# A change to a kernel

A Trainium2 kernel in raw Bass. Each change is traced through the code before it is run; then its result is given, and at the end why.

## The inputs

The reference program's inputs, by name, type and shape:

~~~text
L0_attn_x: float32 [2, 1024, 256]
L0_attn_norm_w: float32 [256]
L0_attn_norm_b: float32 [256]
L0_attn_x_proj_w: float32 [256, 256]
L0_attn_dt_proj_w: float32 [256, 128]
L0_attn_dt_proj_b: float32 [256]
L0_attn_A_log: float32 [256, 64]
L0_attn_D_param: float32 [256]
L0_attn_out_proj_w: float32 [256, 256]
L0_ffn_gate_w: float32 [64, 256]
L0_ffn_gate_bias: float32 [64]
L0_ffn_w_up_shared: float32 [256, 512]
L0_ffn_w_down_shared: float32 [512, 256]
L0_ffn_w1_experts: float32 [64, 256, 128]
L0_ffn_w2_experts: float32 [64, 128, 256]
~~~

## The kernel

This version passes the check below. Parts that the changes do not touch are left out, as marked.

~~~python
import numpy as np
import concourse.bass as bass
from concourse import mybir
from contextlib import ExitStack
P = 128
T = 2048
NBATCH = 2
L = T // NBATCH
D = 256
N = 64
RANK = 128
PERIOD = 64
EXPERTS, TOPK, GROUPS, TOPG = 64, 6, 8, 4
INTER, SHARED = 128, 512
SCALE = 2.5
EPS = 1e-5
BIG = 1e30
TT = T // P
BLK = 8
CH = D // BLK
PAIRS = CH // 2
SL = NBATCH * PAIRS
GRP = 8
PRE = 1
NPRE = PRE * SL
LATE = (BLK - 1) * SL + 7
COMB = 9
MBUF = 3
NPAIR = 80
SLOTS = SL // 2 * (BLK - 1 - PRE)
REST = 8
FIRST = 2
DEFER = 0
NMT = 2 * NPAIR
NXT = NMT
DLEAD, GLEAD, ULEAD = 2, 4, 3
SUB = 4
NPK = 4
NGS = 4
GSLEAD = 8
YPART = {1: (0, 6), 3: (6, 11), 5: (11, 16)}
assert LATE == (BLK - 1) * SL + GSLEAD - 1 and NMT >= (T * TOPK + EXPERTS * (P - 1)) // P
PARTS = 3
ROWS = PARTS * 2 * SUB
RING = 12
def state_space_and_experts(nc, x, xprojT, dtT, vecs, A_l, outT, gateT, gbias, w_up, w_down, w_exp, out):
    f32, bf16 = mybir.dt.float32, mybir.dt.bfloat16
    i32, u32 = mybir.dt.int32, mybir.dt.uint32
    ALU, ACT, AX = mybir.AluOpType, mybir.ActivationFunctionType, mybir.AxisListType
    ctx = ExitStack()
    with ctx:
        def sb(name, shape, dt=f32):
            return ctx.enter_context(nc.sbuf_tensor(name, shape, dt))
        def sem(name):
            return ctx.enter_context(nc.semaphore(name))
        pk_d = nc.dram_tensor("pk_d", (NBATCH * D // (2 * SUB), P, 512), bf16, kind="Internal").ap()
        xg_d = nc.dram_tensor("xg_d", (NXT * P, D), f32, kind="Internal").ap()
        xs_d = nc.dram_tensor("xs_d", (T, D), f32, kind="Internal").ap()
        yg_d = nc.dram_tensor("yg_d", (NMT * P, D), f32, kind="Internal").ap()
        g_d = nc.dram_tensor("g_d", (D, NBATCH, L), f32, kind="Internal").ap()
        ys_d = nc.dram_tensor("ys_d", (D, NBATCH, L), f32, kind="Internal").ap()
        map_d = nc.dram_tensor("map_d", (2 * P, 1), u32, kind="Internal").ap()
        X = sb("X", [P, TT, D])
        XN = sb("XN", [P, TT, D])
        xnT = sb("xnT", [P, 2, T])
        vec = sb("vec", [P, 2, 4])
        wn = sb("wn", [P, TT, TOPK])
        slot = sb("slot", [P, TOPK, TT], i32)
        emap = sb("emap", [1, 2 * P], u32)
        ident = sb("ident", [P, P])
# ... lines 71 to 73 left out
        CB = sb("CB", [P, NBATCH, PERIOD, 32])
        H = sb("H", [P, 2 * GRP, L])
        U = sb("U", [P, 4, L])
        GS = sb("GS", [P, 2, L])
        PK = sb("PK", [P, NPK, 512], bf16)
        sel = sb("sel", [P, SUB, P], bf16)
        YS = sb("YS", [P, 2, P])
        XG = sb("XG", [P, MBUF, 2, D])
        WE = sb("WE", [P, MBUF, 2, 2 * INTER + D])
        W1 = WE[:, :, :, 0:2 * INTER].rearrange("p a u (k i) -> p a u k i", k=2)
        W2 = WE[:, :, :, 2 * INTER:]
        XT = sb("XT", [P, 2, 2, P])
        RL = sb("RL", [P, 2, P])
        AS = sb("AS", [P, 2, P])
        YO = sb("YO", [P, MBUF, 2, D])
        ps = ctx.enter_context(nc.psum_tensor("ps", [P, 8, 512], f32))
# ... lines 90 to 101 left out
        prt = [flat(H[:, 9:10, :]), YO[:, 0:2, :, :].rearrange("p m u d -> p (m u d)").bitcast(bf16)
               .rearrange("p (a t) -> p a t", t=L)]
        gslot = [X[:, 4 * n:4 * n + 4, :].rearrange("p a d -> p (a d)") for n in range(NGS)]
        wup = WE[:, 0, :, :]
        wdn = WE[:, 1, :, :].rearrange("p u (k m) -> p (u k) m", k=2)
        hid = [WE[:, 2, 0, :], WE[:, 2, 1, :], XG[:, 0, :, :].rearrange("p u d -> p (u d)"),
               XG[:, 1, :, :].rearrange("p u d -> p (u d)")]
        shared_out = [RL[:, :, :].rearrange("p u t -> p (u t)"), AS[:, :, :].rearrange("p u t -> p (u t)"),
                      XG[:, 2, 0, :], XG[:, 2, 1, :]]
        wo = sb("wo", [P, 2, D])
        dwo = sb("dwo", [P, 2, D])
        yT = X[:, :, :].rearrange("p a d -> p (a d)").rearrange("p (h b t) -> p h b t", h=2, b=NBATCH)
        sc = U[:, 2, :]
        scb = U[:, 0, :]
        ra = U[:, 1, :]
        rb = H[:, 7, :]
        OH = [H[:, 8 + k // 2, k % 2 * 512:(k % 2 + 1) * 512].bitcast(bf16) for k in range(TOPK)]
        pos = H[:, 11, :]
        tot = H[:, 12, :]
# ... lines 121 to 142 left out
        x_again = sem("x_again")
# ... lines 144 to 149 left out
        consts = sem("consts")
# ... lines 151 to 186 left out
        slots_ready = sem("slots_ready")
# ... lines 188 to 205 left out
        moe_out = sem("moe_out")
        dwo_ready = sem("dwo_ready")
        y_turned = sem("y_turned")
        up_mm = sem("up_mm")
        up_relu = sem("up_relu")
        up_sq = sem("up_sq")
        fin_mm = sem("fin_mm")
        fin_free = sem("fin_free")
        comb = sem("comb")
        out_ready = sem("out_ready")
        s_acur = [sem(f"decay_rates_loaded{b}") for b in range(2)]
        s_pk = [sem(f"parts_loaded{n}") for n in range(NPK)]
        s_gs = [sem(f"g_rows_loaded{n}") for n in range(NGS)]
        g_stored = sem("g_stored")
        g_copied = sem("g_copied")
        ga_bcast = sem("ga_bcast")
        s_we = [sem(f"experts_loaded{b}") for b in range(MBUF)]
        sel_ready = sem("sel_ready")
        s_ys = [sem(f"y_stored{b}") for b in range(2)]
        s_mx = [sem(f"moe_loaded{b}") for b in range(MBUF)]
        s_mo = [sem(f"moe_stored{b}") for b in range(MBUF)]
        s_y = [sem(f"y_{k}_loaded") for k in ("first_half", "second_half", "last_block", "last_groups")]
        s_g = [sem(f"rows_gathered{b}") for b in range(RING)]
        s_os = [sem(f"out_stored{b}") for b in range(2)]
        def row(n):
            return WE[:, n % RING // 4, n % 4 // 2, n % 2 * D:(n % 2 + 1) * D]
        def at_least_0(value):
            return max(value, 0) if isinstance(value, int) else value
        def vector_tile(i):
            return i < NPRE or i >= LATE or i % 4 == 3
        def on_gpsimd(it, c):
            return not vector_tile(it * SL + c) if isinstance(it, int) else c % 4 != 3
        def by_gpsimd(it, c):
            if isinstance(it, int):
                return sum(not vector_tile(i) for i in range(it * SL + c))
            return (it - PRE) * (SL // 4 * 3) + c // 4 * 3 + min(c % 4, 3)
        def by_vector(it, c):
            if isinstance(it, int):
                return sum(vector_tile(i) for i in range(it * SL + c))
            return NPRE + (it - PRE) * (SL // 4) + c // 4
        def by_dma(it, c):
            if isinstance(it, int):
                return sum(not vector_tile(i) and i % 2 == 0 for i in range(it * SL + c))
            return (it - PRE) * (SL // 2) + (c + 1) // 2
        def by_act(it, c):
            if isinstance(it, int):
                return sum(not vector_tile(i) and i % 4 == 1 for i in range(it * SL + c))
            return (it - PRE) * (SL // 4) + (c + 2) // 4
        def dma_slot(c):
            return c // 2 % NGS
        def act_slot(c):
            return c // 4 % 2
        def g_rows_dma(it, c):
            return on_gpsimd(it, c) and c % 2 == 0
        def g_copy_act(it, c):
            return on_gpsimd(it, c) and c % 4 == 1
        def two_g(it, c):
            return isinstance(it, int) and (it * SL + c < NPRE or it * SL + c >= LATE)
        def half_g(it, c):
            return not two_g(it, c) and not on_gpsimd(it, c)
        def a_tile(c):
            return ps[:, 2 * (c % 2):2 * (c % 2) + 2, :].rearrange("p a c -> p (a c)")
        def copy_step(i, k):
            return {(NPRE + 1, 0): 28, (NPRE + 1, 1): 29, (NPRE + 5, 0): 30}.get((i, k), i - 8 + 2 * k)
        def copies(it, s):
            n = it * SL + s if isinstance(it, int) else 3 * SL + s
            return [(k, i - n + s) for i in range(n, n + 10) for k in range(2)
                    if NPRE <= i < LATE and i % 4 == 1 and copy_step(i, k) == n]
        def beyond(it, c):
            return isinstance(it, int) and it * SL + c >= BLK * SL
        PAIR_SLOT = [n for n in range(FIRST, SLOTS - 2) if (n - FIRST) % REST != REST - 1][:NPAIR]
        assert len(PAIR_SLOT) == NPAIR
        def pair_in(n):
            return PAIR_SLOT.index(n) if n in PAIR_SLOT else None
        def pairs_until(n):
            return sum(a <= n for a in PAIR_SLOT)
        block = ctx.enter_context(nc.Block())
        JOBS = ([(kind, 2 * g + h, who) for g in range(4) for kind, who in (("xn2T", "dve"), ("xnT", "act")) for h in range(2)]
                + [("dpre", q, "act") for q in range(3)] + [("dt", q, "dve") for q in range(2)]
                + [("dpre", 3, "act")] + [("dt", q, "dve") for q in range(2, 4)]
                + [("logit", q, "act") for q in range(2)] + [("B", q, "act") for q in range(4)]
                + [("C", q, "dve") for q in range(2)]
                + [("prefix", q, "act") for q in range(4)] + [("dt", q, "dve") for q in range(4, 8)])
        JN = {(k, q): n for n, (k, q, _) in enumerate(JOBS)}
        def bank_user(n):
            return n - 8 if n < 36 else n - 4
        def job_bank(n):
            return n % 8 if n < 36 else n - 36
        assert JN["prefix", 0] == 32 and JN["dt", 4] == 36 and [job_bank(JN["B", q]) for q in (2, 3)] == [4, 5]
        SH_FIRST, SH_LAST = 12, 26
        def shared_bank(step):
            return 4 + step % 2 if step < SH_LAST else 6
        def evac_no(n):
            return sum(1 for _, _, c in JOBS[:n + 1] if c == JOBS[n][2])
        @block.sync
        def _(sp):
# ... lines 302 to 316 left out
            def store_zeros(first, last):
                for c in range(first, last):
                    sp.dma_start(zr[:, 8 * c:8 * c + 8, :], zeros).then_inc(zeros_stored, 16)
# ... lines 320 to 325 left out
            def load_rates(block_no, b):
                sp.dma_start(Acur[:, b, :], Aneg[:, bass.ds(block_no * PAIRS, PAIRS)]).then_inc(s_acur[b], 16)
            def load_sub(block_no, q):
                sub = q // (PAIRS // SUB) * (D // (2 * SUB)) + q % (PAIRS // SUB)
                sp.dma_start(PK[:, q % NPK, :],
                             pk_d[bass.ds(block_no * (PAIRS // SUB) + sub, 1)].rearrange("s (c r) t -> (s r) c t", r=16))\
                    .then_inc(s_pk[q % NPK], 16)
            def load_g(block_no, c):
                b, pair = c // PAIRS % NBATCH, c % PAIRS
                for d2 in (1, 0):
                    sp.dma_start(gslot[dma_slot(c)][d2 * N:(d2 + 1) * N, :],
                                 g_d[bass.ds(block_no * CH + 2 * pair + d2, 1), b, :].broadcast_to((N, L)))\
                        .then_inc(s_gs[dma_slot(c)], 16)
            def store_parts(q, kind, split):
                h, b = q // 2, q % 2
                sp.wait_ge(split, q + 1)
                for a in range(PARTS):
                    src = prt[q % 2][:, kind, :] if a == 2 else prt3[q % 2][:, 2 * kind + a, :]
                    dst = pk_d.rearrange("s (c k f a) t -> (s c) k f a t", k=2, f=2, a=4)
                    c0 = b * D + h * P
                    sp.dma_start(dst[c0:c0 + P, kind, :, a], src.rearrange("p (f t) -> p f t", f=2))\
                        .then_inc(parts_stored, 16)
                if kind == 1:
                    sp.dma_start(g_d[h * P:(h + 1) * P, b, :], l_t[q % 2]).then_inc(g_stored, 16)
# ... lines 350 to 373 left out
            def load_inputs(p):
                sp.dma_start(XG[:, p % MBUF, :, :],
                             xg_d[p * 2 * P:(p + 1) * 2 * P, :].rearrange("(u p) d -> p u d", p=P))\
                    .then_inc(s_mx[p % MBUF], 16)
            def experts_of(p):
                return [sp.value_load(emap[0:1, bass.ds(p * 2 + u, 1)], min_val=0, max_val=EXPERTS - 1)
                        for u in range(2)]
            def load_weights(es, p):
                for u in range(2):
                    sp.dma_start(WE[:, p % MBUF, u, :],
                                 w_exp[bass.ds(es[u], 1)].rearrange("e p n -> (e p) n")).then_inc(s_we[p % MBUF], 16)
            def store_group(F, blk, s):
                par = s // GRP % 2
                sp.wait_ge(y_evac, F + 1)
                b, half = (s // PAIRS), (s // GRP) % 2
                for d2 in range(2):
                    dst = ys_d.rearrange("(k w g q) b (r c) -> k w b q r g c", k=BLK, w=2, q=2, r=PERIOD)
                    dst = dst[bass.ds(blk, 1), half, b, d2].rearrange("k r g c -> (k r) g c")
                    src = YS[d2:P - 1 + d2:2, par, :].rearrange("r (g c) -> r g c", g=GRP)
                    sp.dma_start(dst, src).then_inc(s_ys[par], 16)
            def body(it, moe):
                for s in range(SL):
                    if it == 0 and s == 20:
                        sp.wait_ge(sh_ready, TT)
                        sp.dma_start(xs_d.rearrange("(k p) d -> p k d", p=P), X[:, :, :]).then_inc(xs_stored, 16)
                    if it == PRE and s == 2 * FIRST - 4:
                        sp.wait_ge(scattered, 16 * TT * TOPK)
                        for p in range(MBUF):
                            load_inputs(p)
                            load_weights(experts_of(p), p)
                    if s % PAIRS == 0:
                        if not beyond(it, s + PAIRS):
                            sp.wait_ge(scan_done, it * SL + s)
                            load_rates(it + s // PAIRS, 1 - s // PAIRS)
                    if s % SUB == 0:
                        q = s // SUB + NPK - 1
                        if not beyond(it, q * SUB):
                            sp.wait_ge(dt_bcast, it * SL + (q - NPK + 1) * SUB + 1)
                            load_sub(it + q // (SL // SUB), q % (SL // SUB))
                    c = s + GSLEAD
                    if not beyond(it, c) and g_rows_dma(it, c):
                        n = by_gpsimd(it, c - 2 * NGS)
                        sp.wait_ge(xs_stored, 16)
                        if not isinstance(n, int) or it * SL + c - 2 * NGS >= NPRE:
                            sp.wait_ge(u_pool, n + 3)
                        load_g(it + c // SL, c % SL)
                    if s % GRP == GRP - 1:
                        F = it * 4 + s // GRP - 1
                        if not (isinstance(F, int) and F < 0):
                            ps_, pblk = ((s - GRP), it) if s >= GRP else (s - GRP + SL, it - 1)
                            store_group(F, pblk, ps_)
                    if it == BLK - 1 and s == 2 * GRP - 1:
                        sp.wait_ge(u_pool, by_gpsimd(BLK, 0) + 2)
                        for par in range(2):
                            sp.wait_ge(s_ys[par], 32 * ((BLK - 1) * 2))
                        sp.dma_start(yT[:, 0, :, :], ys_d[0:P, :, :]).then_inc(s_y[0], 16)
                        sp.dma_start(yT[0:P - CH, 1, :, :], ys_d[P:D - CH, :, :]).then_inc(s_y[1], 16)
                    if it == BLK - 1 and s == 26:
                        for par in range(2):
                            sp.wait_ge(s_ys[par], 32 * (BLK * 2 - 1))
                        sp.dma_start(yT[P - CH:, 1, 0, :], ys_d[D - CH:D, 0, :]).then_inc(s_y[2], 16)
                    if moe and s % 2 == 1:
                        n = (it - PRE) * (SL // 2) + s // 2
                        done, taken = pair_in(n - 2), pair_in(n)
                        if done is not None and done + MBUF < NPAIR:
                            es = experts_of(done + MBUF)
                            sp.wait_ge(moe_L2, done + 2)
                            load_weights(es, done + MBUF)
                        if taken is not None and taken + MBUF < NPAIR:
                            sp.wait_ge(moe_T, taken + 1)
                            load_inputs(taken + MBUF)
                        if done is not None:
                            sp.wait_ge(moe_out, done + 3)
                            sp.dma_start(yg_d[done * 2 * P:(done + 1) * 2 * P, :].rearrange("(u p) d -> p u d", p=P),
                                         YO[:, done % MBUF, :, :]).then_inc(s_mo[done % MBUF], 16)
# ... lines 449 to 469 left out
        def _(pool):
            nc.gpsimd.memset(CB[:, :, :, :], 0.0).then_inc(zero_set, 1)
            nc.gpsimd.memset(ident[:, :], 0.0).then_inc(pchain, 1)
            nc.gpsimd.memset(sel[:, :, :], 0.0).then_inc(pchain, 1)
            pool.wait_ge(pchain, 1)
            nc.gpsimd.affine_select(out=ident[:, :], in_=ident[:, :], compare_op=ALU.not_equal, fill=1.0,
                                    base=0, pattern=[[-1, P]], channel_multiplier=1).then_inc(consts, 1)
            nc.gpsimd.memset(tri, 1.0).then_inc(pchain, 1)
            nc.gpsimd.memset(ltri, 1.0).then_inc(pchain, 1)
            nc.gpsimd.memset(onesb, 1.0).then_inc(consts, 1)
            nc.gpsimd.memset(YS[:, 0, 0:1], 0.0).then_inc(u_pool, 2)
            nc.gpsimd.memset(YS[:, 0, 1:2], 0.0).then_inc(moe_L2, 1)
            nc.gpsimd.memset(YS[:, 0, 2:3], 0.0).then_inc(moe_out, 2)
            for par in range(MBUF):
                nc.gpsimd.memset(YS[:, 0, 3 + par:4 + par], 0.0).then_inc(s_mo[par], 16)
            nc.gpsimd.iota(iota_e, pattern=[[1, EXPERTS]], base=0, channel_multiplier=0,
                           allow_small_or_imprecise_dtypes=True).then_inc(consts, 1)
            nc.gpsimd.iota(pid, pattern=[[P, 2]], base=0, channel_multiplier=1,
                           allow_small_or_imprecise_dtypes=True).then_inc(consts, 1)
            pool.wait_ge(pchain, 4)
            tv = tri.rearrange("p (g h) -> p g h", g=GROUPS)
            nc.gpsimd.affine_select(out=tv, in_=tv, compare_op=ALU.is_gt, fill=0.0, base=0,
                                    pattern=[[1, GROUPS], [-1, GROUPS]], channel_multiplier=0)\
                .then_inc(consts, 1)
            nc.gpsimd.affine_select(out=ltri, in_=ltri, compare_op=ALU.is_gt, fill=0.0, base=0,
                                    pattern=[[1, P]], channel_multiplier=-1).then_inc(consts, 1)
            pool.wait_ge(consts, 6)
            for a in range(PARTS):
                for g in range(4):
                    pool.wait_ge(sel_ready, 4 * a + g)
                    v = sel[32 * g:32 * g + 32, :, :].rearrange("p j (h n) -> p j h n", h=2)
                    nc.gpsimd.affine_select(out=v, in_=v, compare_op=ALU.not_equal, fill=1.0, base=-2 * SUB * a,
                                            pattern=[[-2, SUB], [-1, 2], [0, N]], channel_multiplier=1)\
                        .then_inc(sel_ready, 1)
            pool.wait_ge(sel_ready, 4 * PARTS)
            def scatter(n):
                k, t = n // TT, n % TT
                pool.indirect_dma_start(xg_d, bass.IndirectOffsetOnAxis(ap=slot[:, k, t:t + 1].bitcast(u32), axis=0),
                                        XN[:, t, :], None).then_inc(scattered, 16)
            def body(it):
                for s in range(SL):
                    c = s + GLEAD
                    if not beyond(it, c) and on_gpsimd(it, c):
                        rows = gslot[dma_slot(c)] if g_rows_dma(it, c) else GS[:, act_slot(c), :]
                        if g_rows_dma(it, c):
                            pool.wait_ge(s_gs[dma_slot(c)], (by_dma(it, c) - dma_slot(c)) * 32 // NGS + 32)
                        else:
                            pool.wait_ge(g_copied, 2 * by_act(it, c) + 2)
                        pool.wait_ge(scan_done, it * SL + c - 3)
                        b = c // PAIRS % NBATCH
                        nc.gpsimd.tensor_tensor(U[:, c % 4, :], rows, B2[:, b * L:(b + 1) * L],
                                                ALU.mult).then_inc(u_pool, 1)
                    i = it * SL + c - NPRE
                    if 0 <= i < 4 * (DEFER // 3) and i % 4 != 2:
                        scatter(TT * TOPK - DEFER + i // 4 * 3 + min(i % 4, 2))
            def g_split(q, stage):
                h, b = q // 2, q % 2
                if stage == 0:
                    pool.wait_ge(dt_done, q + 1)
                    nc.gpsimd.tensor_tensor(l_t[b], z_t[b], xn2T[:, h, b * L:(b + 1) * L], ALU.mult).then_inc(g_done, 1)
                elif stage == 1:
                    pool.wait_ge(first_g, q + 1)
                    nc.gpsimd.tensor_tensor(u_t[b], l_t[b], prt3[b][:, 2, :], ALU.subtract).then_inc(rest_g, 1)
                else:
                    pool.wait_ge(second_g, q + 1)
                    nc.gpsimd.tensor_tensor(prt[b][:, 1, :], u_t[b], prt3[b][:, 3, :], ALU.subtract).then_inc(split_g, 1)
            def weight(k):
                pool.wait_ge(oh_ready, k + 1)
                if k >= 2:
                    pool.wait_ge(wn_summed, k - 1)
                nc.gpsimd.tensor_tensor(weighted[k % 2], OH[k], sc, ALU.mult).then_inc(oh_sc, 1)
            def position(k):
                pool.wait_ge(pos_ready, 1)
                pool.wait_ge(wn_summed, TOPK)
                nc.gpsimd.tensor_tensor(weighted[k // 2], OH[k], pos, ALU.mult).then_inc(oh_pos, 1)
            def add_shared(first, last):
                for t in range(first, last):
                    pool.wait_ge(sh_copied, t + 1)
                    nc.gpsimd.tensor_tensor(X[:, t, :], shared_out[t % 4], X[:, t, :], ALU.add).then_inc(sh_ready, 1)
            for stage in range(3):
# ... lines 550 to 556 left out
            add_shared(4, 8)
            pool.wait_ge(slots_ready, 1)
            pool.wait_ge(zeros_stored, 16 * (NXT // 8 + 4))
            for n in range(8):
                scatter(n)
# ... lines 562 to 567 left out
                scatter(n)
            add_shared(12, TT)
            for n in range(44, TT * TOPK - DEFER):
                scatter(n)
            for it in range(PRE):
                body(it)
            for it in range(PRE, BLK - 1):
                body(it)
            body(BLK - 1)
            for par in range(MBUF):
                pool.wait_ge(s_mo[par], 16 + 16 * len(range(par, NPAIR, MBUF)))
            for t in range(TT):
                for k in range(TOPK):
                    n = t * TOPK + k
                    pool.wait_ge(comb, at_least_0(n - RING + 1))
                    pool.indirect_dma_start(row(n), None, yg_d,
                                            bass.IndirectOffsetOnAxis(ap=slot[:, k, t:t + 1].bitcast(u32), axis=0))\
                        .then_inc(s_g[n % RING], 16)
        @block.scalar
        def _(act):
            act.wait_ge(stats_ready, 1)
            nc.scalar.activation(rstd[:, :, :], rtmp[:, :, :], ACT.Sqrt).then_inc(sqrt_ready, 1)
            for t in range(TT):
                act.wait_ge(xn_ready, t + 1)
                nc.scalar.activation(XN2[:, t, :], XN[:, t, :], ACT.Copy, scale=rstd[:, 1, t:t + 1]).then_inc(xn2_ready, 1)
            for q in range(8):
                act.wait_ge(job_done, JN["xnT", q] + 1)
# ... lines 595 to 597 left out
            for q in range(4):
                n = JN["dpre", q]
                act.wait_ge(job_done, n + 1)
                nc.scalar.copy(dpre[:, 512 * q:512 * q + 512], ps[:, job_bank(n), :]).then_inc(act_evac, 1)
            def log_of_one_plus(q):
                act.wait_ge(exp_ready, q + 1)
                if q >= 2:
                    act.wait_ge(g_stored, 16 * 2)
                nc.scalar.activation(l_t[q % 2], e_t[q % 2], ACT.Ln, bias=1.0).then_inc(ln_ready, 1)
            def exp_of(q):
                act.wait_ge(z_ready, q + 1)
                nc.scalar.activation(e_t[q % 2], e_t[q % 2], ACT.Exp).then_inc(exp_ready, 1)
            def first_part(q, kind):
                act.wait_ge(g_done if kind else dt_done, q + 1)
                if q >= 2:
                    act.wait_ge(parts_stored, 16 * 12)
                nc.scalar.copy(prt3[q % 2][:, 2 * kind, :], l_t[q % 2] if kind else z_t[q % 2])\
                    .then_inc(first_g if kind else first_t, 1)
            def second_part(q, kind):
                act.wait_ge(rest_g if kind else rest_t, q + 1)
                nc.scalar.copy(prt3[q % 2][:, 2 * kind + 1, :], u_t[q % 2] if kind else e_t[q % 2])\
                    .then_inc(second_g if kind else second_t, 1)
# ... lines 620 to 643 left out
            for h in range(2):
                nc.scalar.activation(dwo[:, h, :], wo[:, h, :], ACT.Copy, scale=vec[:, h, 3:4]).then_inc(dwo_ready, 1)
            def shared_steps(first, last):
                for s in range(first, last):
# ... lines 648 to 655 left out
                    else:
                        t = 4 * q + i - 4
                        act.wait_ge(sh_mm, t + 1)
                        act.wait_ge(sh_ready, at_least_0(t - 3))
                        nc.scalar.copy(shared_out[t % 4], bank[:, 0:D]).then_inc(sh_copied, 1)
            shared_steps(0, SH_FIRST)
            for q in range(4):
                n = JN["prefix", q]
                act.wait_ge(job_done, n + 1)
                dst = pos if q < 2 else tot
                nc.scalar.copy(dst[:, 512 * (q % 2):512 * (q % 2) + 512], ps[:, job_bank(n), :]).then_inc(act_evac, 1)
            shared_steps(SH_FIRST, 20)
            exp_of(2)
# ... lines 669 to 685 left out
            def decay(it, c):
                b, pair = c // PAIRS % NBATCH, c % PAIRS
                if pair == 0:
                    act.wait_ge(s_acur[b], (it + c // SL + 1) * 16)
                act.wait_ge(dt_bcast, it * SL + c + 1)
                nc.scalar.activation(a_tile(c), a_tile(c), ACT.Exp, scale=Acur[:, b, pair:pair + 1]).then_inc(a_ready, 1)
            def turn(h, b, first, last):
                yv = yT[:, h, b, :].rearrange("p (r c) -> p c r", r=PERIOD)[:, first:last, :]
                zv = xnT[:, h, b * L:(b + 1) * L].rearrange("p (c r) -> p c r", r=PERIOD)[:, first:last, :]
                nc.scalar.copy(zv, yv).then_inc(y_turned, 1)
            def evac_group(F, par):
                if isinstance(F, int) and F < 0:
                    return
                act.wait_ge(y_filled, F + 1)
                act.wait_ge(s_ys[par], at_least_0((F - par) * 16))
                nc.scalar.copy(YS[:, par, :], ps[:, 7, 0:P]).then_inc(y_evac, 1)
            def body(it, moe):
                for s in range(SL):
                    if not beyond(it, s + DLEAD):
                        decay(it, s + DLEAD)
                    if it == 0 and s % 2 == 1 and SH_LAST + s // 2 < 2 * TT:
                        shared_steps(SH_LAST + s // 2, SH_LAST + s // 2 + 1)
                    i = s // 2
                    n = (it - PRE) * (SL // 2) + i
                    done, middle, taken = ((pair_in(n - k) if moe and s % 2 == 0 else None) for k in (2, 1, 0))
                    if done is not None:
                        outputs(done)
                    if middle is not None:
                        m = middle + 1
                        act.wait_ge(moe_L1, m)
                        nc.scalar.activation(RL[:, :, :], ps[:, 4, 0:2 * P].rearrange("p (u t) -> p u t", u=2), ACT.Relu)\
                            .then_inc(moe_relu, 1)
                        act.wait_ge(moe_relu, m)
                        act.wait_ge(moe_L2, m)
                        nc.scalar.activation(AS[:, :, :], RL[:, :, :], ACT.Square).then_inc(moe_sq, 1)
                    if taken is not None:
                        act.wait_ge(moe_T, taken + 1)
                        nc.scalar.copy(XT[:, :, :, :].rearrange("p u k t -> p (u k t)"), ps[:, 6, :]).then_inc(moe_xT, 1)
                    for k, c in copies(it, s):
                        act.wait_ge(ga_bcast, 2 * by_act(it, c) + k + 1)
                        if k == 0 and not (isinstance(it, int) and it * SL + c - 8 < NPRE):
                            act.wait_ge(u_pool, by_gpsimd(it, c - 8) + 3)
                        nc.scalar.copy(GS[:, act_slot(c), 512 * k:512 * k + 512], ps[:, 5, :]).then_inc(g_copied, 1)
                    if it == BLK - 1 and s in (20, 21):
                        if s == 20:
                            act.wait_ge(s_y[0], 16)
                        turn(0, s - 20, 0, PERIOD // 4)
                    if it == BLK - 1 and s == SL - 1:
                        act.wait_ge(s_y[1], 16)
                        act.wait_ge(s_y[2], 16)
                        turn(1, 0, 0, PERIOD // 4)
                    if s % GRP == 5:
                        evac_group(it * 4 + s // GRP - 1, (s // GRP - 1) % 2)
            def outputs(p):
                act.wait_ge(moe_L2, p + 2)
                act.wait_ge(s_mo[p % MBUF], p // MBUF * 16 + 16)
                nc.scalar.copy(YO[:, p % MBUF, :, :].rearrange("p u d -> p (u d)"), ps[:, 6, :]).then_inc(moe_out, 1)
            for c in range(DLEAD):
                decay(0, c)
            for it in range(PRE):
                body(it, False)
            for it in range(PRE, BLK - 1):
                body(it, True)
            body(BLK - 1, False)
            evac_group(BLK * 4 - 1, 1)
            act.wait_ge(s_y[3], 32)
            for c in (0, 8):
                turn(1, 1, c, c + 8)
        @block.vector
        def _(dve):
            count = [0]
            def link(ins):
                count[0] += 1
                ins.then_inc(chain, 1)
                dve.wait_ge(chain, count[0])
            V = nc.vector
# ... lines 762 to 772 left out
            link(V.tensor_tensor(nwt[:, 0, :], nwt[:, 0, :], mv[:, :, 1], ALU.mult))
            V.tensor_scalar(rtmp[:, 1, :], nwt[:, 0, :], EPS, None, ALU.add).then_inc(stats_ready, 1)
            dve.wait_ge(sqrt_ready, 1)
            link(V.reciprocal(rstd[:, :, :], rstd[:, :, :]))
# ... lines 777 to 916 left out
            def summed(k, src):
                return V.tensor_reduce(rc[:, 256 + 16 * k:272 + 16 * k], t64(src), AX.X, ALU.add)
# ... lines 919 to 925 left out
            V.tensor_copy(slot[:, :, :], rc[:, 256:256 + 96].rearrange("p (k t) -> p k t", k=TOPK))\
                .then_inc(slots_ready, 1)
            dve.wait_ge(zeros_stored, 16 * (NXT // 8 + 4))
            for b in range(2):
# ... lines 930 to 934 left out
                V.tensor_copy(cv[N:P, :, 1:512:34], cp[N:P, :, :]).then_inc(dve_evac, 1)
            dve.wait_ge(slots_ready, 1)
            steps_of_two(1)
            dve.wait_ge(split_t, 4)
            dve.wait_ge(g_done, 4)
            def product(it, c, k):
                b = c // PAIRS % NBATCH
                if two_g(it, c):
                    dve.wait_ge(g_bcast, 2 * by_vector(it, c) + 2)
                    V.tensor_tensor(U[:, c % 4, :].rearrange("p (a c) -> p a c", a=2), ps[:, 4:6, :],
                                    B2[:, b * L:(b + 1) * L].rearrange("p (a c) -> p a c", a=2), ALU.mult)\
                        .then_inc(g_used, 2)
                else:
                    dve.wait_ge(g_bcast, 2 * by_vector(it, c) + k + 1)
                    V.tensor_tensor(U[:, c % 4, 512 * k:512 * k + 512], ps[:, 4, :],
                                    B2[:, b * L + 512 * k:b * L + 512 * k + 512], ALU.mult).then_inc(g_used, 1)
            def scan(it, s):
# ... lines 952 to 955 left out
                if s % GRP == 0:
                    dve.wait_ge(y_filled, at_least_0(it * 4 + s // GRP - 1))
                if on_gpsimd(it, s):
                    dve.wait_ge(u_pool, by_gpsimd(it, s) + 3)
# ... lines 960 to 962 left out
                V.tensor_tensor_scan(H[:, (s // GRP % 2) * GRP + s % GRP, :],
                                     a_tile(s), U[:, s % 4, :], 0.0, ALU.mult, ALU.add).then_inc(scan_done, 1)
            def body(it, moe):
                for s in range(SL):
                    scan(it, s)
                    if not beyond(it, s + 1) and half_g(it, s + 1):
                        product(it, s + 1, 1)
                    if not beyond(it, s + ULEAD) and not on_gpsimd(it, s + ULEAD):
                        product(it, s + ULEAD, 0)
                    if isinstance(it, int) and it == BLK - 1 and s >= COMB:
                        for n in range(TT * TOPK * (s - COMB) // (SL - COMB), TT * TOPK * (s - COMB + 1) // (SL - COMB)):
                            combine(n)
            def combine(n):
                t, k = n // TOPK, n % TOPK
                dve.wait_ge(s_g[n % RING], 16 * (n // RING + 1))
                if n:
                    dve.wait_ge(comb, n)
                else:
                    dve.wait_ge(x_again, 16)
                V.scalar_tensor_tensor(XN[:, t, :], row(n), wn[:, t, k:k + 1], XN[:, t, :], ALU.mult, ALU.add)\
                    .then_inc(comb, 1)
            for c in range(ULEAD):
                product(0, c, 0)
            for it in range(PRE):
                body(it, False)
            for it in range(PRE, BLK - 1):
                body(it, True)
            body(BLK - 1, False)
            dve.wait_ge(comb, TT * TOPK)
            for t in range(TT):
                dve.wait_ge(fin_mm, t + 1)
                V.tensor_tensor(XN[:, t, :], ps[:, t % 7, 0:D], XN[:, t, :], ALU.add)\
                    .then_inc(out_ready, 1)
        @block.tensor
        def _(pe):
            mm = nc.tensor.matmul
            def shared_step(s):
                q, i = s // 8, s % 8
                o = ps[:, shared_bank(s), :]
                if s > SH_LAST:
                    if i <= 4:
                        pe.wait_ge(up_sq, 4 * q + i)
                    else:
                        pe.wait_ge(sh_copied, 4 * q + i - 4)
                elif i < 2:
                    pe.wait_ge(sh_copied, at_least_0(4 * q - 2 + i + 1))
                elif i < 6:
                    pe.wait_ge(up_sq, 4 * q + i - 1)
                else:
                    pe.wait_ge(sh_copied, 4 * q + i - 5)
                if i < 4:
                    for k in range(2):
                        ins = nc.tensor.matmul(o, wup[:, k, i * P:(i + 1) * P], xnT[:, k, 512 * q:512 * q + 512],
                                               start=(k == 0), stop=(k == 1))
                    ins.then_inc(up_mm, 1)
                else:
                    pe.wait_ge(up_sq, 4 * q + 4)
                    for k in range(4):
                        nc.tensor.matmul(o[:, 0:D], hid[k][:, (i - 4) * P:(i - 3) * P], wdn[:, k, :],
                                         start=(k == 0), stop=False)
                    t = 4 * q + i - 4
                    pe.wait_ge(dwo_ready, 2)
                    for h in range(2):
                        ins = nc.tensor.matmul(o[:, 0:D], xnT[:, h, t * P:(t + 1) * P], dwo[:, h, :],
                                               start=False, stop=(h == 1))
                    ins.then_inc(sh_mm, 1)
            for n, (kind, q, _) in enumerate(JOBS):
# ... lines 1030 to 1040 left out
                if kind in ("xnT", "xn2T"):
                    if n == 0:
                        pe.wait_ge(consts, 1)
                    src = XN if kind == "xnT" else XN2
                    h, g4 = q % 2, q // 2
# ... lines 1046 to 1085 left out
            def y_rows(F, s, first, last):
                b = s // PAIRS
                hb = H[:, (s // GRP % 2) * GRP:(s // GRP % 2) * GRP + GRP, :]\
                    .rearrange("p g (c r) -> p g c r", r=PERIOD)
                if first == 0:
                    pe.wait_ge(scan_done, (F + 1) * GRP)
                    pe.wait_ge(y_evac, F)
                for i in range(first, last):
                    for j in range(4):
                        o = ps[32 * j:32 * j + 32, 7, 0:P].rearrange("p (g c) -> p g c", g=GRP)
                        ins = mm(o, CB[:, b, 16 * j + i, :], hb[:, :, :, 16 * j + i], start=(i == 0), stop=(i == 15))
                if last == 16:
                    ins.then_inc(y_filled, 1)
            def parts_for(it, c):
                q = c // SUB
                pe.wait_ge(s_pk[q % NPK], (it * (SL // SUB // NPK) + q // NPK + 1) * 16)
            def spread(g, c, bank):
                return mm(ps[:, bank, :], sel[32 * g:32 * g + ROWS, c % SUB, :],
                          PK[32 * g:32 * g + ROWS, c // SUB % NPK, :], start=True, stop=True)
            def bcast_dt(it, c):
                parts_for(it, c)
                pe.wait_ge(scan_done, at_least_0(it * SL + c - 1))
                spread(0, c, 2 * (c % 2))
                spread(1, c, 2 * (c % 2) + 1).then_inc(dt_bcast, 1)
            def bcast_g(it, c, k):
                v = by_vector(it, c)
                parts_for(it, c)
                if two_g(it, c):
                    pe.wait_ge(g_used, 2 * v)
                    if it * SL + c >= LATE:
                        pe.wait_ge(moe_relu, NPAIR)
                        pe.wait_ge(g_copied, 2 * by_act(BLK, 0))
                    spread(2, c, 4)
                    spread(3, c, 5).then_inc(g_bcast, 2)
                else:
                    pe.wait_ge(g_used, 2 * v + k)
                    spread(2 + k, c, 4).then_inc(g_bcast, 1)
            def bcast_ga(it, c, k):
                a = by_act(it, c)
                parts_for(it, c)
                if isinstance(it, int) and it * SL + c == NPRE + 1:
                    pe.wait_ge(g_used, 2 * NPRE)
                if k or not isinstance(a, int) or a:
                    pe.wait_ge(g_copied, 2 * a + k)
                spread(2 + k, c, 5).then_inc(ga_bcast, 1)
            def body(it, moe):
                for s in range(SL):
                    i = s // 2
                    n = (it - PRE) * (SL // 2) + i
                    done, middle, taken = ((pair_in(n - k) if moe and s % 2 == 0 else None) for k in (2, 1, 0))
                    if not beyond(it, s + DLEAD):
                        bcast_dt(it, s + DLEAD)
                    for k, c in ((1, s + 2), (0, s + GLEAD)):
                        if not beyond(it, c) and half_g(it, c):
                            if moe and pairs_until(n - 1):
                                pe.wait_ge(moe_relu, pairs_until(n - 1))
                            elif isinstance(it, int) and it == BLK - 1:
                                pe.wait_ge(moe_relu, NPAIR)
                            bcast_g(it, c, k)
                    if s % 2 == 1:
                        for k, c in copies(it, s):
                            bcast_ga(it, c, k)
                    if done is not None:
                        second_layer(done, pairs_until(n - 1))
                    if middle is not None:
                        c = s + 3 - s % 4
                        pe.wait_ge(g_used, 2 * by_vector(it, c) + 1 + s % 4 // 2)
                        pe.wait_ge(moe_xT, middle + 1)
                        pe.wait_ge(s_we[middle % MBUF], middle // MBUF * 32 + 32)
                        for u in range(2):
                            for k in range(2):
                                ins = mm(ps[:, 4, u * P:(u + 1) * P], W1[:, middle % MBUF, u, k, :], XT[:, u, k, :],
                                         start=(k == 0), stop=(k == 1))
                        ins.then_inc(moe_L1, 1)
                    if taken is not None:
                        pe.wait_ge(s_mx[taken % MBUF], taken // MBUF * 16 + 16)
                        pe.wait_ge(moe_out, pairs_until(n - 2) + 2)
                        for k in range(4):
                            ins = nc.tensor.transpose(ps[:, 6, k * P:(k + 1) * P],
                                                      XG[:, taken % MBUF, k // 2, k % 2 * P:(k % 2 + 1) * P], ident[:, :])
                        ins.then_inc(moe_T, 1)
                    F = it * 4 + s // GRP - 1
                    if not (isinstance(F, int) and F < 0) and s % GRP in YPART:
                        y_rows(F, (s // GRP * GRP - GRP) % SL, *YPART[s % GRP])
                    if not beyond(it, s + GLEAD) and two_g(it, s + GLEAD):
                        bcast_g(it, s + GLEAD, 0)
                    if it == 0 and s % 2 == 0 and SH_LAST + s // 2 < 2 * TT:
                        shared_step(SH_LAST + s // 2)
                    if s % 2 == 0:
                        for k, c in copies(it, s):
                            bcast_ga(it, c, k)
            def second_layer(p, copied):
                pe.wait_ge(moe_sq, p + 1)
                pe.wait_ge(moe_xT, copied)
                for u in range(2):
                    ins = mm(ps[:, 6, u * D:(u + 1) * D], AS[:, u, :], W2[:, p % MBUF, u, :], start=True, stop=True)
                ins.then_inc(moe_L2, 1)
            pe.wait_ge(sel_ready, 12)
            bcast_g(0, 0, 0)
            for c in range(DLEAD):
                bcast_dt(0, c)
            for c in range(1, GLEAD):
                bcast_g(0, c, 0)
            for it in range(PRE):
                body(it, False)
            for it in range(PRE, BLK - 1):
                body(it, True)
            body(BLK - 1, False)
            def project(t, h):
                return mm(ps[:, t % 7, 0:D], xnT[:, h, t * P:(t + 1) * P], wo[:, h, :], start=(h == 0), stop=(h == 1))
            y_rows(BLK * 4 - 1, SL - GRP, 0, 16)
            pe.wait_ge(g_used, 2 * by_vector(BLK, 0))
            pe.wait_ge(g_copied, 2 * by_act(BLK, 0))
            pe.wait_ge(moe_out, NPAIR + 2)
            pe.wait_ge(y_turned, 3)
            for t in range(TT // 2):
                pe.wait_ge(out_ready, at_least_0(t - 6))
                project(t, 0)
                project(t, 1).then_inc(fin_mm, 1)
            for t in range(TT // 2, TT - 1):
                pe.wait_ge(out_ready, t - 6)
                project(t, 0)
            for t in range(TT // 2, TT - 1):
                pe.wait_ge(y_turned, 4 + t // 12)
                project(t, 1).then_inc(fin_mm, 1)
            pe.wait_ge(out_ready, TT - 7)
            project(TT - 1, 0)
            project(TT - 1, 1).then_inc(fin_mm, 1)
def kernel(**inputs):
# ... lines 1215 to 1219 left out
    def rows(m):
        return m.reshape(2, P, -1).transpose(1, 0, 2)
# ... lines 1222 to 1237 left out
    args = [nc.dram_tensor(k, v.shape, mybir.dt.from_np(v.dtype), kind="ExternalInput").ap() for k, v in arrays.items()]
    args.append(nc.dram_tensor("out_dram", (T, D), mybir.dt.float32, kind="ExternalOutput").ap())
# ... lines 1240 to 1243 left out
~~~

## The check

Each version is built for the chip and then run in the instruction-level simulator with its race detector on. The run must end, and the outputs must be finite and agree with the reference within bounds. A version can fail by a data race, a semaphore race, a deadlock, NaN or inf, wrong values, a read of memory that it has not written, or a refusal by the build. The simulator fills memory that was never written with NaN and refuses most reads of bytes that still belong to an earlier tile.

## Change 1, to the kernel above

~~~diff
--- before.py
+++ after.py
@@ -24,11 +24,13 @@
 PRE = 1
 NPRE = PRE * SL
 LATE = (BLK - 1) * SL + 7
-COMB = 9
+COMB = 2
+ON_PE = 4
+EARLY = 12
 MBUF = 3
 NPAIR = 80
 SLOTS = SL // 2 * (BLK - 1 - PRE)
-REST = 8
+REST = 14
 FIRST = 2
 DEFER = 0
 NMT = 2 * NPAIR
@@ -108,6 +110,7 @@
                XG[:, 1, :, :].rearrange("p u d -> p (u d)")]
         shared_out = [RL[:, :, :].rearrange("p u t -> p (u t)"), AS[:, :, :].rearrange("p u t -> p (u t)"),
                       XG[:, 2, 0, :], XG[:, 2, 1, :]]
+        scaled = [XT[:, u, k, :] for u in range(2) for k in range(2)] + [RL[:, 0, :], RL[:, 1, :], AS[:, 0, :], AS[:, 1, :]]
         wo = sb("wo", [P, 2, D])
         dwo = sb("dwo", [P, 2, D])
         yT = X[:, :, :].rearrange("p a d -> p (a d)").rearrange("p (h b t) -> p h b t", h=2, b=NBATCH)
@@ -212,6 +215,8 @@
         fin_mm = sem("fin_mm")
         fin_free = sem("fin_free")
         comb = sem("comb")
+        scaled_ident = sem("scaled_ident")
+        rows_summed = sem("rows_summed")
         out_ready = sem("out_ready")
         s_acur = [sem(f"decay_rates_loaded{b}") for b in range(2)]
         s_pk = [sem(f"parts_loaded{n}") for n in range(NPK)]
@@ -279,6 +284,12 @@
             return PAIR_SLOT.index(n) if n in PAIR_SLOT else None
         def pairs_until(n):
             return sum(a <= n for a in PAIR_SLOT)
+        def rows_in(s):
+            return [((s - COMB) // 2, ON_PE // 2 * (s % 2) + k) for k in range(ON_PE // 2)] if COMB <= s < COMB + 2 * TT else []
+        def sums(t):
+            return ps[:, 6, 0:D]
+        def added(t, k):
+            return 3 * t + k - ON_PE + 1
         block = ctx.enter_context(nc.Block())
         JOBS = ([(kind, 2 * g + h, who) for g in range(4) for kind, who in (("xn2T", "dve"), ("xnT", "act")) for h in range(2)]
                 + [("dpre", q, "act") for q in range(3)] + [("dt", q, "dve") for q in range(2)]
@@ -522,6 +533,21 @@
                     i = it * SL + c - NPRE
                     if 0 <= i < 4 * (DEFER // 3) and i % 4 != 2:
                         scatter(TT * TOPK - DEFER + i // 4 * 3 + min(i % 4, 2))
+                    n = it * SL + c - (LATE - EARLY)
+                    if n == 0:
+                        for par in range(MBUF):
+                            pool.wait_ge(s_mo[par], 16 + 16 * len(range(par, NPAIR, MBUF)))
+                    if 0 <= n < EARLY:
+                        gather(n)
+            def gather(n):
+                t, k = n // TOPK, n % TOPK
+                if t >= 2 and k < ON_PE:
+                    pool.wait_ge(rows_summed, t - 1)
+                elif t >= 2:
+                    pool.wait_ge(comb, added(t - 2, k))
+                pool.indirect_dma_start(row(n), None, yg_d,
+                                        bass.IndirectOffsetOnAxis(ap=slot[:, k, t:t + 1].bitcast(u32), axis=0))\
+                    .then_inc(s_g[n % RING], 16)
             def g_split(q, stage):
                 h, b = q // 2, q % 2
                 if stage == 0:
@@ -574,15 +600,8 @@
             for it in range(PRE, BLK - 1):
                 body(it)
             body(BLK - 1)
-            for par in range(MBUF):
-                pool.wait_ge(s_mo[par], 16 + 16 * len(range(par, NPAIR, MBUF)))
-            for t in range(TT):
-                for k in range(TOPK):
-                    n = t * TOPK + k
-                    pool.wait_ge(comb, at_least_0(n - RING + 1))
-                    pool.indirect_dma_start(row(n), None, yg_d,
-                                            bass.IndirectOffsetOnAxis(ap=slot[:, k, t:t + 1].bitcast(u32), axis=0))\
-                        .then_inc(s_g[n % RING], 16)
+            for n in range(EARLY, TT * TOPK):
+                gather(n)
         @block.scalar
         def _(act):
             act.wait_ge(stats_ready, 1)
@@ -693,6 +712,15 @@
                 yv = yT[:, h, b, :].rearrange("p (r c) -> p c r", r=PERIOD)[:, first:last, :]
                 zv = xnT[:, h, b * L:(b + 1) * L].rearrange("p (c r) -> p c r", r=PERIOD)[:, first:last, :]
                 nc.scalar.copy(zv, yv).then_inc(y_turned, 1)
+            def scale_ident(m):
+                t, k = m // ON_PE, m % ON_PE
+                if m == 0:
+                    act.wait_ge(consts, 1)
+                    act.wait_ge(slots_ready, 1)
+                if t >= 2:
+                    act.wait_ge(rows_summed, t - 1)
+                nc.scalar.activation(scaled[m % len(scaled)], ident[:, :], ACT.Copy, scale=wn[:, t, k:k + 1])\
+                    .then_inc(scaled_ident, 1)
             def evac_group(F, par):
                 if isinstance(F, int) and F < 0:
                     return
@@ -734,6 +762,9 @@
                         act.wait_ge(s_y[1], 16)
                         act.wait_ge(s_y[2], 16)
                         turn(1, 0, 0, PERIOD // 4)
+                    if it == BLK - 1:
+                        for t, k in rows_in(s + 1):
+                            scale_ident(t * ON_PE + k)
                     if s % GRP == 5:
                         evac_group(it * 4 + s // GRP - 1, (s // GRP - 1) % 2)
             def outputs(p):
@@ -747,6 +778,8 @@
             for it in range(PRE, BLK - 1):
                 body(it, True)
             body(BLK - 1, False)
+            for t, k in rows_in(SL + 1):
+                scale_ident(t * ON_PE + k)
             evac_group(BLK * 4 - 1, 1)
             act.wait_ge(s_y[3], 32)
             for c in (0, 8):
@@ -969,18 +1002,27 @@
                         product(it, s + 1, 1)
                     if not beyond(it, s + ULEAD) and not on_gpsimd(it, s + ULEAD):
                         product(it, s + ULEAD, 0)
-                    if isinstance(it, int) and it == BLK - 1 and s >= COMB:
-                        for n in range(TT * TOPK * (s - COMB) // (SL - COMB), TT * TOPK * (s - COMB + 1) // (SL - COMB)):
-                            combine(n)
-            def combine(n):
-                t, k = n // TOPK, n % TOPK
+                    if it == BLK - 1:
+                        two_of_a_row_block(s)
+            def combine(t, k):
+                n = t * TOPK + k
                 dve.wait_ge(s_g[n % RING], 16 * (n // RING + 1))
-                if n:
-                    dve.wait_ge(comb, n)
+                if t == 0 and k == ON_PE:
+                    dve.wait_ge(x_again, 16)
                 else:
-                    dve.wait_ge(x_again, 16)
+                    dve.wait_ge(comb, added(t, k) - 1)
                 V.scalar_tensor_tensor(XN[:, t, :], row(n), wn[:, t, k:k + 1], XN[:, t, :], ALU.mult, ALU.add)\
                     .then_inc(comb, 1)
+            def two_of_a_row_block(s):
+                t = (s - COMB) // 2
+                if COMB <= s < COMB + 2 * TT:
+                    if t and s % 2 == 0:
+                        add_sum(t - 1)
+                    combine(t, ON_PE + s % 2)
+            def add_sum(t):
+                dve.wait_ge(rows_summed, t + 1)
+                dve.wait_ge(comb, 3 * t + 2)
+                V.tensor_tensor(XN[:, t, :], sums(t), XN[:, t, :], ALU.add).then_inc(comb, 1)
             for c in range(ULEAD):
                 product(0, c, 0)
             for it in range(PRE):
@@ -988,7 +1030,10 @@
             for it in range(PRE, BLK - 1):
                 body(it, True)
             body(BLK - 1, False)
-            dve.wait_ge(comb, TT * TOPK)
+            for s in (SL, SL + 1):
+                two_of_a_row_block(s)
+            add_sum(TT - 1)
+            dve.wait_ge(comb, 3 * TT)
             for t in range(TT):
                 dve.wait_ge(fin_mm, t + 1)
                 V.tensor_tensor(XN[:, t, :], ps[:, t % 7, 0:D], XN[:, t, :], ALU.add)\
@@ -1171,9 +1216,23 @@
                         bcast_g(it, s + GLEAD, 0)
                     if it == 0 and s % 2 == 0 and SH_LAST + s // 2 < 2 * TT:
                         shared_step(SH_LAST + s // 2)
+                    if it == BLK - 1:
+                        for t, k in rows_in(s):
+                            add_row(t, k)
                     if s % 2 == 0:
                         for k, c in copies(it, s):
                             bcast_ga(it, c, k)
+            def add_row(t, k):
+                n = t * TOPK + k
+                if n == 0:
+                    pe.wait_ge(moe_out, NPAIR + 2)
+                if t and k == 0:
+                    pe.wait_ge(comb, 3 * t)
+                pe.wait_ge(scaled_ident, t * ON_PE + k + 1)
+                pe.wait_ge(s_g[n % RING], 16 * (n // RING + 1))
+                ins = mm(sums(t), scaled[(t * ON_PE + k) % len(scaled)], row(n), start=(k == 0), stop=(k == ON_PE - 1))
+                if k == ON_PE - 1:
+                    ins.then_inc(rows_summed, 1)
             def second_layer(p, copied):
                 pe.wait_ge(moe_sq, p + 1)
                 pe.wait_ge(moe_xT, copied)
@@ -1193,6 +1252,9 @@
             body(BLK - 1, False)
             def project(t, h):
                 return mm(ps[:, t % 7, 0:D], xnT[:, h, t * P:(t + 1) * P], wo[:, h, :], start=(h == 0), stop=(h == 1))
+            for s in (SL, SL + 1):
+                for t, k in rows_in(s):
+                    add_row(t, k)
             y_rows(BLK * 4 - 1, SL - GRP, 0, 16)
             pe.wait_ge(g_used, 2 * by_vector(BLK, 0))
             pe.wait_ge(g_copied, 2 * by_act(BLK, 0))
@@ -1200,6 +1262,8 @@
             pe.wait_ge(y_turned, 3)
             for t in range(TT // 2):
                 pe.wait_ge(out_ready, at_least_0(t - 6))
+                if t == 6:
+                    pe.wait_ge(comb, 3 * TT)
                 project(t, 0)
                 project(t, 1).then_inc(fin_mm, 1)
             for t in range(TT // 2, TT - 1):
~~~

### Trace

1. The hunks in order.
 - Constants: COMB 9→2, ON_PE=4, EARLY=12, REST 8→14 (spacing of the expert pairs).
 - `scaled`: eight [P,128] views over XT (4), RL (2), AS (2).
 - New semaphores `scaled_ident`, `rows_summed`; helpers `rows_in`, `sums` (bank 6, columns 0:256), `added`.
 - Pool: twelve gathers into WE rows move into `body`, the rest go through `gather(n)`; the old tail loop is removed.
 - ACT: `scale_ident` writes `scaled` from `ident` and `wn`.
 - DVE: combines only k=4,5 and adds bank 6 with `add_sum`; `comb` now ends at 48.
 - PE: `add_row` in block 7 and after it; `project(6)` gains a `comb` wait.

2. REST. SL=32, BLK=8, PRE=1, so SLOTS=96. `range(2, 94)` has 92 numbers; the skipped n-2 are 13,27,41,55,69,83, leaving 86, cut to 80, so the assert holds. Index 79 is n-2 = 6*14+1 = 85, so n=87. Its middle is slot 88 and its outputs slot 89: block 6, s=18, with the store on the sync queue at s=19. Longer runs of 13 keep the same waits: weights reload after `moe_L2, done + 2`, transposes after `moe_out, pairs_until(n - 2) + 2`, bank 4 by `moe_relu, pairs_until(n - 1)`. Nothing there counts on a rest.

3. Early gathers. LATE=231, so n = 32*it + c - 219 with c=s+4. At it=6, s=23, n=0; at s=31, n=8; at it=7, s=0..2, n=9..11. Each n occurs once, and the tail does `range(EARLY, 96)`. All twelve have t<2, so they wait only for the n==0 lines.
 Do they overwrite weights that PE still reads? At n==0 each `s_mo[par]` must reach 16 plus 16 per pair of that slot: every store has landed. Each store waited `moe_out, done + 3`, and ACT's `outputs` waited `moe_L2, p + 2`, so both layers of all 80 pairs are finished. The yg_d rows have landed by the same wait. The Trainium skill's DMA page says only the full count of 16 means the data has landed; these waits are full counts.

4. Can Pool's new wait at block 6, s=23 deadlock? It needs sync at s=19, which needs ACT and PE at s=18. Pool has by then multiplied every c≤26 (c=27 is a vector tile), so U suffices for the scans through 27. At s≤19 sync asks `u_pool` only for c-8≤18, and ACT's copies for c up to 25 or so ask for c-8. The wait can be met.

5. Ring reuse. `row(n)` with RING=12: n and n-12 share a place, that is t-2 and the same k. For k<4 the wait is `rows_summed, t - 1`: PE has finished row block t-2. For k=4 at t=2 it is `comb, added(0,4)` = 1, for k=5 it is 2. For n=95 (t=15, k=5): added(13,5)=41. Each s_g has one transfer in flight, since the earlier reader waited for its full 16*(n//12+1) before releasing the place.

6. `comb` by hand. DVE s=2: combine(0,4) →1 after `x_again`; s=3: combine(0,5) waits 1, →2; s=4: add_sum(0) waits 2, →3, then combine(1,4) waits 3, →4; s=5: →5. Middle, t=7: s=16 add_sum(6) →21, combine(7,4) waits 21, →22. Last: s=32 add_sum(14) →45, combine →46; s=33 →47; add_sum(15) waits 47, →48. Final wait 3*16=48. Every value comes from DVE alone, each after a wait on the previous one, so the XN read-modify-writes are chained. The `x_again` load's line is left out; the old code waited for it in this block as well, and what is printed does not place it. The sync `body` for block 7 does not contain it.

7. `scaled`. m=t*4+k over eight places; m-8 is t-2, guarded by `rows_summed, t - 1`. For m<8 are the former users finished? XT is read by PE in layer 1, AS in layer 2, RL by ACT's Square. ACT passed `moe_L2` 81 in `outputs(79)` at block 6, before its s=1 of block 7. PE matmuls complete in program order by the TensorE page of the Trainium skill, so XT and AS are free; layer 2 waited `moe_sq`, so the RL read is done. `ident` is ready by `consts, 1`. `wn` is written in lines left out; ACT waits `slots_ready`, and in block 7 it is also far behind DVE's later increments through `y_filled`. The scale operand is [P,1] per partition, legal for ACT.

8. Coverage. PE: s=2 gives t=0,k=0,1; s=3 gives k=2,3; s=31 gives t=14,k=2,3; s=32,33 after the body give t=15. ACT uses `rows_in(s + 1)`, s=0..31 covering 1..32, then `rows_in(SL + 1)`=33. m runs 0..63 in order, so `scaled_ident, t * ON_PE + k + 1` names the right increment. diag(wn) transposed times the row is the weighted row, [128,256] in one bank, start at k=0 and stop at k=3. Rows 4,5 are added by DVE: six in all.

9. Bank 6. The last expert reader is `outputs(79)`; the first `add_row` waits `moe_out, NPAIR + 2`. The start of t≥1 waits `comb, 3 * t`, which includes add_sum(t-1). add_sum waits `rows_summed, t + 1`. Between k=1 and k=2 other matmuls write banks 0-5 and 7 only, so no other start clears bank 6. `project(6)` waits comb 48, and project(13) waits `out_ready` 7. add_sum takes one PSUM and one SBUF input, which is legal.

10. Cycle in block 7? PE at even s waits add_sum of DVE at the same s. That DVE step first needs scan(s) (decay at ACT s-2), product(s+3) and product(s+1,1), whose broadcasts PE issued at s-1, before that step's `add_row`, and `rows_summed` t from PE s-1. All earlier. PE needs ACT s-1; ACT s-1 needs `dt_bcast` from PE s-1 and `rows_summed` from two PE steps before. ACT's evac at s%8==5 needs y_rows of the same PE step, which precedes its `add_row`, itself needing from ACT only s-1. No loop.

11. The outer waits of ACT. At s=20 `s_y[0]` needs sync s=15, hence evac F=28 at ACT s=13, and all Pool products, which finish at Pool s=2 before any gather that waits. At s=31 `s_y[2]` needs F=29 from ACT s=21. Both are behind. Then scale 32, PE 32 with comb 45 from DVE s=32, scale 33, add_sum(15). PE goes on to the last y_rows, ACT's evac 31 follows, and `project(6)`'s comb 48 comes from DVE before its `fin_mm` loop. The removed Pool tail took only the `s_mo` waits (moved) and the old comb wait (replaced in step 5).

12. Forecast: no step leaves a fault. The riskiest new access is the early gather into WE, closed by the `s_mo[par]` waits at n==0; next is the shared use of bank 6, closed by `pe.wait_ge(comb, 3 * t)`. The remaining doubt lies in the left-out lines for `x_again` and `wn`. A pass is expected.

Verdict before the run: it passes the check (chance of passing: 86 in 100).

### Result

The version passed the check. It also gave the right result on a Trainium2 chip.

## Why change 1 passed

A near version deadlocked:

~~~text
DeadlockException: Deadlock detected!
simulate(): machine quiescent with 5 timeline(s) still parked — deadlock:
  Core 0: PE waits for DVE, DVE waits for PE.
  Core 0: PE is stuck at I-14482 (EventSemaphore, just before kernel.py:1231): comb (Sem180) is 44 and must be >= 45. DVE I-8436 (TensorTensor, kernel.py:1025) would add 1, but comes 1 instruction after I-8435, where DVE is stuck.
  Core 0: DVE is stuck at I-8435 (EventSemaphore, just before kernel.py:1025): rows_summed (Sem182) is 15 and must be >= 16. PE I-14492 (Matmult, kernel.py:1231) would add 1, but comes 7 instructions after I-14482, where PE is stuck.
[cut]
~~~

From that version to this one:

~~~diff
--- before.py
+++ after.py
@@ -1031,4 +1031,6 @@
                 body(it, True)
             body(BLK - 1, False)
+            for s in (SL, SL + 1):
+                two_of_a_row_block(s)
             add_sum(TT - 1)
             dve.wait_ge(comb, 3 * TT)
~~~

The easiest place to break is the tail after block 7. With `COMB = 2` and TT = 16, the sixteen row blocks need steps 2 to 33, but the body runs only steps 0 to 31. PE makes up its part with `for s in (SL, SL + 1)` around `add_row`. DVE must do the same with `for s in (SL, SL + 1):` and `two_of_a_row_block(s)`.

The counts fix this. `comb` rises by 3 per row block. The body's step 31 ends with combine(14, 5), which leaves it at 42 + 2 = 44. Step 32 runs `add_sum(t - 1)` for t = 15, which is add_sum(14), giving 45, then combine(15, 4) gives 46. Step 33 gives 47, and `add_sum(TT - 1)` gives 48.

On PE, `pe.wait_ge(comb, 3 * t)` wants 45 before the first matmul of block 15 restarts bank 6.

The near version lacks exactly these two lines, so DVE goes straight to `add_sum(TT - 1)`. The message shows both sides: I-14482 on PE sees `comb` 44 and needs 45, while I-8435 on DVE sees `rows_summed` 15 and needs 16, which only I-14492, behind I-14482, would supply. The rule, from the code and the message, is that each engine blocks at its own wait, so each engine's body and tail together must cover the same steps. The near version on a chip: not run.

The trace in hindsight. The forecast was right. Step 6 decided it: it runs the DVE tail to 45, 46, 47 and 48, and step 11 places "comb 45 from DVE s=32" at PE's step 32, ahead of PE's last two pairs of rows, which is the increment the near version lacked. Step 12 named other accesses as riskiest, but the tail had already been closed. Step 6 on `x_again` and step 7 on `wn` rested partly on left-out lines; the passing run settles that neither fails this check, and the correct chip result is one separate observation.

To carry over. When per-step work on two engines that wait on each other spills past the loop they share, check that each engine's body and tail together cover the same steps, and recount the semaphore to the last wait.
